# A change to a kernel

A Trainium2 kernel in raw Bass. Each change is traced through the code before it is run; then its result is given, and at the end why.

## The inputs

From the reference program:

~~~python
kernel_name = 'mk_perceiver_d1_seqx_r4_4e488f'
~~~

The reference program's inputs, by name, type and shape:

~~~text
x: float32 [64, 32, 256]
ctx_768: float32 [64, 257, 192]
mask_BxS_bf1: bool [64, 32]
mask_BxS2_bf1: bool [64, 257]
L0_xattn_Wq: float32 [256, 128]
L0_xattn_Wk: float32 [192, 128]
L0_xattn_Wv: float32 [192, 256]
L0_xattn_W_film_in: float32 [256, 512]
L0_xattn_b_film_in: float32 [512]
L0_xattn_W_film_out: float32 [256, 512]
L0_xattn_b_film_out: float32 [512]
L0_xattn_g_norm_in: float32 [256]
L0_xattn_b_norm_in: float32 [256]
L0_xattn_g_norm_out: float32 [256]
L0_xattn_b_norm_out: float32 [256]
L0_xattn_g_ffn: float32 [256]
L0_xattn_b_ffn: float32 [256]
L0_xattn_W1: float32 [256, 1024]
L0_xattn_b1: float32 [1024]
L0_xattn_W2: float32 [1024, 256]
L0_xattn_b2: float32 [256]
L0_xattn_log_dt: float32 [256]
L0_xattn_A_re: float32 [256, 64]
L0_xattn_A_im: float32 [256, 64]
L0_xattn_C_re: float32 [256, 64]
L0_xattn_C_im: float32 [256, 64]
L0_xattn_D_skip: float32 [256]
L0_xattn_mod_gate: float32 []
L0_attn_wq: float32 [256, 256]
L0_attn_wk: float32 [256, 256]
L0_attn_wv: float32 [256, 256]
L0_attn_wo: float32 [256, 256]
L0_ffn_w1: float32 [8, 256, 128]
L0_ffn_b1: float32 [8, 128]
L0_ffn_w2: float32 [8, 128, 256]
L0_ffn_b2: float32 [8, 256]
L0_ffn_centroids: float32 [8, 256]
L0_ffn_w_route: float32 [8, 256]
~~~

## The kernel

This version passes the check below. Parts that the changes do not touch are left out, as marked.

~~~python
from contextlib import ExitStack
import numpy as np
import concourse.bass as bass
from concourse import mybir
from concourse.alu_op_type import AluOpType as ALU
F32 = mybir.dt.float32
I32 = mybir.dt.int32
U8 = mybir.dt.uint8
ACT = mybir.ActivationFunctionType
AXX = mybir.AxisListType.X
ET = mybir.EngineType
NB, T, D = 64, 32, 256
G, DV = 257, 192
H, DH = 4, 32
TOPK, NS = 32, 64
HID, NE = 1024, 8
BT = 128 // T
NT = NB // BT
EPS = 1e-5
SCALE = float(1.0 / np.sqrt(np.float32(DH)))
TAKEN = -3.0e38
MASKED = 1.0e30
MAGIC = 12582912.0
RSQRT0 = float(0x5F3759DF)
TWO_PI = 2 * np.pi
PI_HI = 6.28125
PI_LO = float(TWO_PI - 6.28125)
PI_IN = 3.1415925
WEXP = [0, 1, 2, 3, 4, 5, 6, 7, 8, 16, 24, 0, 8, 16, 24, 1]
NP, NPOW = 11, len(WEXP)
class Tile:
    def __init__(self, base, c):
        self.base, self.c, self.p = base, c, c % 2
        self.static = isinstance(base, int)
        self.n = base + c
    def count(self, per, more):
        if self.static:
            v = per * (self.base + self.c) + more
            return v if v > 0 else None
        return self.base * per + (per * self.c + more)
    def half(self, per, more):
        if self.static:
            v = per * ((self.base + self.c) // 2) + more
            return v if v > 0 else None
        return self.base * (per // 2) + (per * (self.c // 2) + more)
def wait(eng, sem, value):
    if value is not None:
        eng.wait_ge(sem, value)
def wait_apart(eng, sem, value, passed):
    wait(eng, sem, value)
    if value is not None and not isinstance(value, int):
        eng.sem_inc(passed, 1)
def build(nc, d, out):
    with ExitStack() as ctx:
        def sb(name, shape, dt=F32):
            return ctx.enter_context(nc.sbuf_tensor(name, shape, dt))
        def pb(name):
            return ctx.enter_context(nc.psum_tensor(name, [128, 512], F32))
        def sem(name):
            return ctx.enter_context(nc.semaphore(name))
        mask_dram = nc.dram_tensor("mask_scratch", [NT, BT * G], F32, kind="Internal").ap()
        any_dram = nc.dram_tensor("any_scratch", [NB, 1], F32, kind="Internal").ap()
        x_all = sb("x_all", [128, NT, D])
# ... lines 64 to 68 left out
        film1 = sb("film1", [128, 4 * D])
        film2 = sb("film2", [65, 4 * D])
        w1 = sb("w1", [128, 2, HID])
        expw = sb("expw", [128, NPOW, D])
# ... lines 73 to 88 left out
        text_m = sb("text_m", [128, NB])
# ... lines 90 to 95 left out
        ang = sb("ang", [128, 2 * NPOW, D])
        flat = {"ang": ang[:, :, :].rearrange("p a b -> p (a b)")}
        at = {"ang": 0}
        def over(buf, *shape):
            n = int(np.prod(shape))
            v = flat[buf][:, at[buf]:at[buf] + n]
            at[buf] += n
            assert v.shape[1] == n
            if len(shape) == 1:
                return v
            if len(shape) == 2:
                return v.rearrange("p (a b) -> p a b", a=shape[0])
            return v.rearrange("p (a b c) -> p a b c", a=shape[0], b=shape[1])
# ... lines 109 to 115 left out
        prob = sb("prob", [128, BT, G])
# ... lines 117 to 175 left out
        s4 = sb("s4", [128, 4, D])
        s4c = sb("s4c", [128, 8, D])
        s4a = sb("s4a", [128, 2, D])
        uu = sb("uu", [128, 4, D])
        brow = uu[0:65, :, :].rearrange("p a b -> p (a b)")
        logdt = sb("logdt", [128, D])
        phase = sb("phase", [128, 9])
        kern_t = sb("kern_t", [T, D])
        hot = sb("hot", [128, 2 * T - 1])
        one0 = sb("one0", [1, T])
        dskip = sb("dskip", [1, D])
        dft_k = sb("dft_k", [T, 3, 128])
# ... lines 188 to 191 left out
        gin = sb("gin", [128, D])
        bin_ = sb("bin", [128, D])
        mgate = sb("mgate", [128, 1])
        film_t = sb("film_t", [128, D])
# ... lines 196 to 199 left out
        awk = e_w1[:, 0, 2 * D:4 * D].rearrange("p (a b) -> p a b", a=2)
        wvT = e_w1[:, 1, 0:2 * DV].rearrange("p (a b) -> p a b", a=2)
        cent = sb("cent", [NE, D])
        cent2 = ang[0:NE, 0, :]
        cent_s = sb("cent_s", [NE, 1])
        cent_r = sb("cent_r", [NE, 1])
        vm8 = sb("vm8", [NB, G], U8)
        valid = flat["ang"][0:NB, D:D + G]
        vm = sb("vm", [NB, G])
        anyv = sb("anyv", [NB, 3])
        anyb = sb("anyb", [128, NB])
        tm8 = sb("tm8", [128, NB], U8)
        S = [pb("S0"), pb("S1")]
        PA = pb("PA")
        B0, B1 = pb("B0"), pb("B1")
        C0 = pb("C0")
        D0, D1 = pb("D0"), pb("D1")
        names = ("ld_w ld_film ld_s4 ld_cent ld_any scratch_out wk_zero chain_v chain_a chain_g chain_p "
                 "bnx_done rsx_done ldx setup_dt setup_ang setup_mul setup_exp setup_turn setup_red setup_sin setup_prod kt_mm kt_sb kf_mm kf_sb "
                 "film_mm film_sb b1_mm w1_sb b1_sb ld_w2 qkw_mm qkw_sb cent_ss cent_rs cent_n cent_t setup_v ones_set tm_ready "
                 "xln_v xT_mm xT_a qT_mm qT_a qk_mm qk_a sc_mm mr1_v nmax_v exp_a prob_v rsum_v wsel_g am_mm am_a amT_mm amT_a z_mm z_v zT_mm zT_a "
                 "fin_mm xf_v fwd_mm had_v inv_mm y_a y_mm xt_v st0_v rs0_g xtb_g hn_v hT_mm hT_a w1a_mm w1b_mm ga_a gb_a h2_mm xt2_v st1_v rs1_g "
                 "xb_g x1_v st2_v rs2_g xl2_v xT2_mm xT2_a v_mm v_a s_mm nmaxc_v pc_a pt_v r_mm r_a o2_mm x2_v st3_v rs3_g inorm_g "
                 "xl3_v xT3_mm xT3_a lg_mm dots_a nbest_v ed_a gate_v gT_mm gT_a e1a_mm e1b_mm g2a_a g2b_a eo_mm acc_v fin_v bn_v av_v").split()
        s = {n: sem(n) for n in names}
        chains = {n: sem("self_" + n) for n in "tm g0 g1 g2 g3 len bn0 bn1 bn2 bn3 top taken u xhat xf logit best pg rsd yb rsc pn pT".split()}
        passed_v, passed_g = sem("passed_v"), sem("passed_g")
        ld_ctx = [sem("ld_ctx0"), sem("ld_ctx1")]
        st_out = [sem("st_out0"), sem("st_out1")]
        LD_CENT, LD_S4, LD_FILM, LD_W, LD_W2 = 16 * 13, 16 * 14, 16 * 8, 16 * 17, 16 * 3
        LOOP0, LOOPS = 3, (NT - 3) // 2 * 2
        def tiles(base, first):
            return [Tile(base, first - k) if not isinstance(base, int) or 0 <= first - k < NT else None for k in range(4)]
        def next_tile(a):
            return None if not a or (a.static and a.n == NT - 1) else Tile(a.base, a.c + 1)
        def run(engine, step):
            for n in range(1, LOOP0):
                step(*tiles(0, n))
            with nc.Fori(0, LOOPS - 1, 2, engines=(engine,)) as base:
                for n in range(2):
                    step(*tiles(base, LOOP0 + n))
            for n in range(LOOP0 + LOOPS, NT + 3):
                step(*tiles(0, n))
        block = ctx.enter_context(nc.Block())
        @block.sync
        def _(sp):
            def load(dst, src, to):
                sp.dma_start(dst, src).then_inc(s[to], 16)
            for k in range(4):
                load(x_all[:, 4 * k:4 * k + 4, :], d["x"][:, 4 * k:4 * k + 4, :], "ldx")
            load(vm8[:, :], d["vmask"], "ld_cent")
            load(ident[:, :], d["ident"], "ld_cent")
            load(cent[:, :], d["cent"], "ld_cent")
            load(sel[:, :], d["sel"], "ld_cent")
            load(wq[:, :, :], d["Wq"], "ld_cent")
            for h in range(H):
                load(tm8[T * h:T * h + T, :], d["tmaskT"], "ld_cent")
            sp.wait_ge(s["wk_zero"], 1)
            for h in range(H):
                load(wk_pad[DH * h:DH * h + DH, h, :], d["WkT"][DH * h:DH * h + DH, :], "ld_cent")
            load(logdt[:, :], d["log_dt"].broadcast_to([128, D]), "ld_s4")
            for k, n in enumerate(("A_re", "A_im", "C_re", "C_im")):
                for half in range(2):
                    load(s4[NS * half:NS * half + NS, k, :], d[n], "ld_s4")
            load(phase[:, :], d["phase"], "ld_s4")
            load(hot[:, :], d["hot"], "ld_s4")
            load(one0[:, :], d["one0"], "ld_s4")
            load(dskip[:, :], d["D_skip"], "ld_s4")
            load(dft_k[:, :, :], d["dft_k"], "ld_s4")
            sp.wait_ge(s["setup_v"], 1)
            load(mask_dram.rearrange("a (b g) -> (a b) g", b=BT), vm[:, :], "scratch_out")
            load(any_dram, anyv[:, 2:3], "scratch_out")
            sp.wait_ge(s["scratch_out"], 32)
            load(anyb[:, :], any_dram.rearrange("b o -> o b").broadcast_to([128, NB]), "ld_any")
            late_loads = [
# ... lines 275 to 285 left out
            def step(a, b, c, dd):
                if a:
                    wait(sp, s["z_v"], a.count(1, -1))
                    at = ld_ctx[a.p]
                    sp.dma_start(ctx_t1[a.p][:, :, :], d["ctxT1"][a.n]).then_inc(at, 16)
                    sp.dma_start(ctx_t2[a.p][0:64, :, :], d["ctxT2"][a.n]).then_inc(at, 16)
                    sp.dma_start(ctx_t2[a.p][64:65, :, :], mask_dram[a.n].rearrange("(o b g) -> o b g", o=1, b=BT)).then_inc(at, 16)
                    sp.dma_start(ctx_n[a.p][:, :, :, :], d["ctx_n"][a.n]).then_inc(at, 16)
                    for k in range(BT):
                        sp.dma_start(ctx_l[a.p][T * k:T * k + T, :], d["ctx_l"][a.n, k].broadcast_to([T, DV])).then_inc(at, 16)
                if dd:
                    wait(sp, s["fin_v"], dd.count(1, 1))
                    sp.dma_start(out[dd.n], out_sb[dd.p][:, :]).then_inc(st_out[dd.p], 16)
            step(Tile(0, 0), None, None, None)
            for dst, src, to in late_loads:
                load(dst, src, to)
            step(Tile(0, 1), None, None, None)
            sp.wait_ge(s["qkw_mm"], 1)
            load(e_w1[:, :, :], d["e_w1"], "ld_w2")
            sp.wait_ge(s["setup_prod"], 1)
            load(w2, d["W2"], "ld_w2")
            load(e_w2, d["e_w2"], "ld_w2")
            for n in range(1, LOOP0):
# ... lines 309 to 314 left out
            for p in range(2):
                sp.wait_ge(st_out[p], 16 * NT // 2)
        N_CTX = 16 * (4 + BT)
        @block.gpsimd
        def _(pool):
            count = [0]
            def newton(w, h, y, t):
                yield lambda: nc.gpsimd.tensor_scalar(y.bitcast(I32), w.bitcast(I32), -0.5, RSQRT0, ALU.mult, ALU.add)
                for _ in range(3):
                    yield lambda: nc.gpsimd.tensor_scalar(t, y, y, h, ALU.mult, ALU.mult)
                    yield lambda: nc.gpsimd.tensor_scalar(y, t, 1.5, y, ALU.add, ALU.mult)
            def newton_wide(w, y, h, t):
                yield lambda: nc.gpsimd.tensor_scalar(h, w, -0.5, None, ALU.mult)
                yield lambda: nc.gpsimd.tensor_scalar(y.bitcast(I32), w.bitcast(I32), -0.5, RSQRT0, ALU.mult, ALU.add)
                for _ in range(3):
                    yield lambda: nc.gpsimd.tensor_tensor(t, y, y, ALU.mult)
                    yield lambda: nc.gpsimd.tensor_tensor(t, t, h, ALU.mult)
                    yield lambda: nc.gpsimd.tensor_scalar(t, t, 1.5, None, ALU.add)
                    yield lambda: nc.gpsimd.tensor_tensor(y, y, t, ALU.mult)
            def chained(ops, done):
                ops = list(ops)
                for k, op in enumerate(ops):
                    ins = op()
                    if k + 1 < len(ops):
                        ins.then_inc(s["chain_g"], 1)
                        count[0] += 1
                        pool.wait_ge(s["chain_g"], count[0])
                    else:
                        ins.then_inc(s[done], 1)
            nc.gpsimd.memset(wk_pad[:, :, :], 0.0).then_inc(s["wk_zero"], 1)
            pool.wait_ge(s["wk_zero"], 1)
            nc.gpsimd.memset(qk2[64:65, :, :, :], 1.0).then_inc(s["ones_set"], 1)
# ... lines 347 to 357 left out
            def chain(ops, done, name, tile):
                ops = list(ops)
                links = len(ops) - 1
                for k, op in enumerate(ops):
                    ins = op()
                    if k < links:
                        ins.then_inc(chains[name], 1)
                        wait_apart(pool, chains[name], tile.count(links, k + 1), passed_g)
                    else:
                        ins.then_inc(s[done], 1)
            def norm(k, tile):
                wait_apart(pool, s[f"st{k}_v"], tile.count(1, 1), passed_g)
                w, h, y, t = (var_in[k][:, i:i + 1] for i in range(4))
                v = mv[k][:, 1:2]
                chain([lambda: nc.gpsimd.tensor_scalar(h, v, EPS, -0.5, ALU.add, ALU.mult),
                       lambda: nc.gpsimd.tensor_scalar(w, v, EPS, None, ALU.add),
                       *newton(w, h, rstd[k][:, 0:1], t)], f"rs{k}_g", f"g{k}", tile)
            def length(tile):
                w, h, y, t = (var_in[3][:, i:i + 1] for i in range(4))
                v = mv[3][:, 1:2]
                wait_apart(pool, s["rs3_g"], tile.count(1, 1), passed_g)
                chain([lambda: nc.gpsimd.tensor_scalar(h, v, -0.5, None, ALU.mult),
                       *newton(v, h, y, t),
                       lambda: nc.gpsimd.tensor_scalar(t, rstd[3][:, 0:1], w, y, ALU.mult, ALU.mult),
                       lambda: nc.gpsimd.tensor_scalar(inorm[:, :], t, float(D) ** -0.5, 1e12, ALU.mult, ALU.min)], "inorm_g", "len", tile)
            def step(a, b, c, dd):
                def weights(t, q):
                    wait_apart(pool, chains["tm"], t.count(1, 1), passed_g)
                    wait_apart(pool, s["rsum_v"], t.count(2, q + 1), passed_g)
                    wait_apart(pool, s["am_mm"], t.count(1, 0), passed_g)
                    for k in (2 * q, 2 * q + 1):
                        nc.gpsimd.tensor_scalar(wsel[:, k, :], sel[:, :], rsum_row[:, k:k + 1], tm_tile[:, k:k + 1], ALU.mult, ALU.mult).then_inc(s["wsel_g"], 1)
                if b:
                    weights(b, 1)
                if a:
                    wait_apart(pool, s["wsel_g"], a.count(4, 0), passed_g)
                    nc.gpsimd.tensor_copy(tm_tile[:, :], text_m[:, bass.ds(a.n * BT, BT)]).then_inc(chains["tm"], 1)
                if c:
                    wait_apart(pool, s["x1_v"], c.count(1, 0), passed_g)
                    nc.gpsimd.tensor_tensor(xb_c[:, :], x_all[:, c.n, :], bout[:, :], ALU.add).then_inc(s["xb_g"], 1)
                    norm(1, c)
                    norm(2, c)
                if b:
                    norm(0, b)
                    nc.gpsimd.tensor_tensor(xt_b[:, :], xt[:, :], b2[:, :], ALU.add).then_inc(s["xtb_g"], 1)
                if c:
                    norm(3, c)
                    length(c)
                if a:
                    weights(a, 0)
# ... lines 408 to 412 left out
        def _(act):
            A = nc.scalar.activation
            def copy(dst, src, done):
                A(dst, src, ACT.Copy).then_inc(s[done], 1)
            def gelus(dst, half, bank, bias, mm, done, tile):
                wait(act, s[mm], tile.count(1, 1))
                for k in range(4 * half, 4 * half + 4):
                    ins = A(dst[:, k, :], bank[:, 128 * (k % 4):128 * (k % 4) + 128], ACT.Gelu, bias=bias[:, k:k + 1])
                ins.then_inc(s[done], 1)
            def query(a):
                wait(act, s["xT_mm"], a.count(1, 1))
                copy(xT[:, :], PA[:, 0:D], "xT_a")
                wait(act, s["qT_mm"], a.count(1, 1))
                copy(qT[:, :], PA[:, D:D + 128], "qT_a")
            def keyed(a):
                wait(act, s["qk_mm"], a.count(1, 1))
                A(qk1[:, :, :, :].rearrange("p b h t -> p h b t"), S[0][:, :].rearrange("p (h b t) -> p h b t", h=H, b=BT), ACT.Copy)
                A(qk2[0:64, :, :, :].rearrange("p b h t -> p h b t"), S[1][0:64, :].rearrange("p (h b t) -> p h b t", h=H, b=BT), ACT.Copy).then_inc(s["qk_a"], 1)
            def step(a, b, c, dd):
                one = lambda t: t.count(1, 1)
                following = next_tile(a)
                def exps(q):
                    for k in range(2):
                        wait(act, s["mr1_v"], a.count(4, 2 * q + k + 1))
                        A(expo[:, 2 * q + k, :], S[k][:, 0:G], ACT.Exp, bias=nmax[:, 2 * q + k:2 * q + k + 1], scale=SCALE).then_inc(s["exp_a"], 1)
# ... lines 438 to 450 left out
                if dd:
                    wait(act, s["nbest_v"], one(dd))
                    A(e_d[:, :], logit[:, :], ACT.Exp, bias=nbest[:, :]).then_inc(s["ed_a"], 1)
                if b:
                    wait(act, s["zT_mm"], one(b))
                    A(zT1[:, :], PA[:, 256:384], ACT.Copy)
                    A(zT2[0:64, :], PA[0:64, 384:512], ACT.Copy).then_inc(s["zT_a"], 1)
                if dd:
                    wait(act, s["gT_mm"], one(dd))
                    copy(gateT[:, :], PA[0:NE, 0:128], "gT_a")
                    gelus(act2, 0, D1, e_b1, "e1a_mm", "g2a_a", dd)
                if c:
                    wait(act, s["xT2_mm"], one(c))
                    copy(xT2[:, :], C0[:, 0:D], "xT2_a")
                if a:
                    exps(1)
                if c:
                    wait(act, s["v_mm"], one(c))
                    A(xmT[:, :], C0[:, D:2 * D], ACT.Copy)
                    copy(v_c[:, :], C0[:, 0:D], "v_a")
                if b:
                    wait(act, s["inv_mm"], one(b))
                    copy(yb[:, :], B0[:, D:2 * D], "y_a")
                if c:
                    wait(act, s["nmaxc_v"], one(c))
                    A(p_c[:, :], C0[:, D:D + T], ACT.Exp, bias=nmax_c[:, :], accum_out=sum_c[:, :]).then_inc(s["pc_a"], 1)
                if dd:
                    gelus(act2, 1, D0, e_b1, "e1b_mm", "g2b_a", dd)
                if c:
                    wait(act, s["r_mm"], one(c))
                    A(r_c[:, :, :, :].rearrange("p j b t -> p b j t"), C0[:, D:2 * D].rearrange("p (b j t) -> p b j t", b=BT, j=2), ACT.Copy).then_inc(s["r_a"], 1)
                if following:
                    query(following)
                if b:
                    wait(act, s["hT_mm"], one(b))
                    copy(hT[:, :], B0[:, 0:D], "hT_a")
                if following:
                    keyed(following)
                if b:
                    gelus(act1, 0, B1, b1, "w1a_mm", "ga_a", b)
                    gelus(act1, 1, B0, b1, "w1b_mm", "gb_a", b)
            act.wait_ge(s["ld_s4"], LD_S4)
            A(logdt[:, :], logdt[:, :], ACT.Exp).then_inc(s["setup_dt"], 1)
            act.wait_ge(s["setup_ang"], 1)
            for j, power in enumerate(WEXP):
                A(ang[:, j, :], s4a[:, 1, :], ACT.Copy, scale=float(power)).then_inc(s["setup_mul"], 1)
            act.wait_ge(s["setup_mul"], NPOW)
            A(ang[:, NPOW:NPOW + NP, :], ang[:, 0:NP, :], ACT.Identity, scale=1 / TWO_PI, bias=phase[:, 0:1])
            A(ang[:, NPOW + NP:2 * NPOW, :], ang[:, NP:NPOW, :], ACT.Identity, scale=1 / TWO_PI, bias=phase[:, 1:2]).then_inc(s["setup_turn"], 1)
            for j, power in enumerate(WEXP):
                ins = A(expw[:, j, :], s4a[:, 0, :], ACT.Exp, scale=float(power))
            ins.then_inc(s["setup_exp"], 1)
            query(Tile(0, 0))
            keyed(Tile(0, 0))
            step(*tiles(0, 0))
            act.wait_ge(s["setup_red"], 1)
            A(ang[:, 0:NP, :], ang[:, 0:NP, :], ACT.Sin, bias=phase[:, 2:3])
            A(ang[:, NP:NPOW, :], ang[:, NP:NPOW, :], ACT.Sin, bias=phase[:, 3:4]).then_inc(s["setup_sin"], 1)
            act.wait_ge(s["kt_mm"], 1)
            copy(kern_t[:, :], D1[0:T, 0:D], "kt_sb")
            act.wait_ge(s["kf_mm"], 1)
            for k in range(2):
                A(kern_f[:, k, :], D1[:, k * D:(k + 1) * D], ACT.Copy)
# ... lines 514 to 516 left out
        def _(dve):
            V = nc.vector
            n_chain = [0]
            def link(ins):
                ins.then_inc(s["chain_v"], 1)
                n_chain[0] += 1
                dve.wait_ge(s["chain_v"], n_chain[0])
            dve.wait_ge(s["ldx"], 64)
            for t in range(NT):
                V.bn_stats(bn_x[:, t % 2, :], x_all[:, t, :]).then_inc(s["bn_v"], 1)
                dve.wait_ge(s["bn_v"], t + 1)
                ins = V.bn_aggr(mean_x[:, t, :], bn_x[:, t % 2, :])
            ins.then_inc(s["bnx_done"], 1)
            dve.wait_ge(s["ld_cent"], LD_CENT)
            link(V.tensor_copy(valid, vm8[:, :]))
            V.tensor_scalar(vm[:, :], valid, MASKED, -MASKED, ALU.mult, ALU.add)
            link(V.reduce_max(anyv[:, 0:1], valid, AXX))
            link(V.reciprocal(anyv[:, 1:2], anyv[:, 0:1]))
            V.tensor_tensor(anyv[:, 2:3], anyv[:, 0:1], anyv[:, 1:2], ALU.mult).then_inc(s["setup_v"], 1)
            link(V.tensor_tensor(cent2[:, :], cent[:, :], cent[:, :], ALU.mult))
            V.reduce_sum(cent_s[:, :], cent2[:, :], AXX).then_inc(s["cent_ss"], 1)
            dve.wait_ge(s["setup_dt"], 1)
            V.tensor_tensor(s4a[:, 0, :], logdt[:, :], s4[:, 0, :], ALU.mult)
            V.tensor_tensor(s4a[:, 1, :], logdt[:, :], s4[:, 1, :], ALU.mult).then_inc(s["setup_ang"], 1)
            dve.wait_ge(s["ld_any"], 16)
            link(V.tensor_copy(text_m[:, :], tm8[:, :]))
            V.scalar_tensor_tensor(text_m[:, :], text_m[:, :], 1.0 / H, anyb[:, :], ALU.mult, ALU.mult).then_inc(s["tm_ready"], 1)
            dve.wait_ge(s["rsx_done"], 1)
            def setup_late():
                dve.wait_ge(s["setup_turn"], 1)
                turn = ang[:, NPOW:2 * NPOW, :]
                link(V.tensor_scalar(turn, turn, MAGIC, -MAGIC, ALU.add, ALU.add))
                link(V.scalar_tensor_tensor(ang[:, 0:NPOW, :], turn, -PI_HI, ang[:, 0:NPOW, :], ALU.mult, ALU.add))
                link(V.scalar_tensor_tensor(ang[:, 0:NPOW, :], turn, -PI_LO, ang[:, 0:NPOW, :], ALU.mult, ALU.add))
                V.tensor_scalar(ang[:, 0:NP, :], ang[:, 0:NP, :], phase[:, 5:6], phase[:, 6:7], ALU.min, ALU.max)
                V.tensor_scalar(ang[:, NP:NPOW, :], ang[:, NP:NPOW, :], phase[:, 7:8], phase[:, 8:9], ALU.min, ALU.max).then_inc(s["setup_red"], 1)
                dve.wait_ge(s["ld_film"], LD_FILM)
                dve.wait_ge(s["film_mm"], 1)
                for rows, f_in, f_out, dst in ((slice(0, 128), B0, B1, film1), (slice(0, 64), D0, D1, film2)):
                    V.scalar_tensor_tensor(dst[rows, 0:D], f_in[rows, 0:D], mgate[rows, :], gin[rows, :], ALU.mult, ALU.mult)
                    link(V.scalar_tensor_tensor(film_t[rows, :], f_in[rows, 0:D], mgate[rows, :], bin_[rows, :], ALU.mult, ALU.mult))
                    V.scalar_tensor_tensor(dst[rows, D:2 * D], f_in[rows, D:2 * D], mgate[rows, :], film_t[rows, :], ALU.mult, ALU.add)
                    link(V.tensor_scalar(dst[rows, 2 * D:4 * D], f_out[rows, :], mgate[rows, :], None, ALU.mult))
                r = slice(64, 65)
                link(V.tensor_scalar(brow2[r, 0:D], brow[r, 0:D], mgate[r, :], 1.0, ALU.mult, ALU.add))
                V.tensor_tensor(film2[r, 0:D], brow2[r, 0:D], gin[r, :], ALU.mult)
                link(V.tensor_tensor(brow2[r, D:2 * D], brow2[r, 0:D], bin_[r, :], ALU.mult))
                V.scalar_tensor_tensor(film2[r, D:2 * D], brow[r, D:2 * D], mgate[r, :], brow2[r, D:2 * D], ALU.mult, ALU.add)
                V.tensor_scalar(film2[r, 2 * D:3 * D], brow[r, 2 * D:3 * D], mgate[r, :], 1.0, ALU.mult, ALU.add)
                V.tensor_scalar(film2[r, 3 * D:4 * D], brow[r, 3 * D:4 * D], mgate[r, :], None, ALU.mult).then_inc(s["film_sb"], 1)
                dve.wait_ge(s["setup_exp"], 1)
                dve.wait_ge(s["setup_sin"], 1)
                link(V.tensor_tensor(expw[:, :, :], expw[:, :, :], ang[:, 0:NPOW, :], ALU.mult))
                lo, hi = slice(0, NS), slice(NS, 2 * NS)
                wr, wi = s4c[:, 0, :], s4c[:, 1, :]
                V.tensor_scalar(s4c[lo, 0, :], expw[lo, 1, :], -1.0, None, ALU.add)
                V.tensor_scalar(s4c[hi, 0, :], expw[hi, NPOW - 1, :], -1.0, None, ALU.add)
# ... lines 574 to 600 left out
                link(tt(expw[:, 11:15, :], expw[:, 11:15, :], wide(t3, 4), ALU.mult))
                link(tt(uu[:, :, :], uu[:, :, :], expw[:, 11:15, :], ALU.add))
                for k in range(4):
                    ins = tt(ang[:, 8 * k:8 * k + 8, :], expw[:, 0:8, :], uu[:, k, :].rearrange("p (o b) -> p o b", o=1).broadcast_to([128, 8, D]), ALU.mult)
                ins.then_inc(s["setup_prod"], 1)
                dve.wait_ge(s["b1_mm"], 1)
                V.tensor_tensor(b1[:, :], B0[:, 0:HID // 128], b1raw[:, :], ALU.add)
                for k in range(2):
                    V.tensor_scalar(w1[:, k, :], w1[:, k, :], gffn[:, k:k + 1], None, ALU.mult)
                dve.wait_ge(s["qkw_mm"], 1)
                V.tensor_scalar(qk_w[:, :, :].rearrange("p a b -> p (a b)"), C0[:, :], 0.25, None, ALU.mult)
                dve.wait_ge(s["cent_rs"], 1)
                link(V.tensor_scalar(cent_r[:, :], cent_r[:, :], 1e12, None, ALU.min))
                V.tensor_scalar(cent[:, :], cent[:, :], cent_r[:, :], None, ALU.mult).then_inc(s["cent_n"], 1)
                dve.wait_ge(s["cent_t"], 1)
                V.tensor_copy(route[:, :, NE:2 * NE], B1[:, 0:2 * NE].rearrange("p (a b) -> p a b", a=2)).then_inc(s["qkw_sb"], 1)
                dve.wait_ge(s["kf_sb"], 1)
            def stats(k, src, tile, done):
                V.bn_stats(bn[k][:, :], src).then_inc(chains[f"bn{k}"], 1)
                wait_apart(dve, chains[f"bn{k}"], tile.count(1, 1), passed_v)
                V.bn_aggr(mv[k][:, :], bn[k][:, :]).then_inc(s[done], 1)
            def norm_input(t):
                V.tensor_scalar(xln[t.p][:, :], x_all[:, t.n, :], mean_x[:, t.n, 0:1], rs_x[:, 0, bass.ds(t.n, 1)], ALU.subtract, ALU.mult).then_inc(s["xln_v"], 1)
                V.tensor_scalar(xhat[t.p][:, :], x_all[:, t.n, :], mean_x[:, t.n, 0:1], rs_x[:, 1, bass.ds(t.n, 1)], ALU.subtract, ALU.mult).then_inc(chains["xhat"], 1)
            TOP_AT = ((0, 2, 6, 8), (4, 10, 12, 14))
            def step(a, b, c, dd):
                one = lambda t: t.count(1, 1)
                following = next_tile(a)
                def maxima(a, q):
                    for k in range(2):
                        wait_apart(dve, s["sc_mm"], a.count(4, 2 * q + k + 1), passed_v)
                        V.max(top[:, 2 * q + k, 0:8], S[k][:, 0:G]).then_inc(chains["top"], 1)
                    wait(dve, chains["top"], a.count(16, TOP_AT[q][0] + 2))
                    V.tensor_scalar(nmax[:, 2 * q:2 * q + 2], top[:, 2 * q:2 * q + 2, 0], -SCALE, None, ALU.mult).then_inc(s["nmax_v"], 1)
                def take(a, q):
                    for k in range(2):
                        V.match_replace(work[:, 2 * q + k, :], top[:, 2 * q + k, 0:8], S[k][:, 0:G], TAKEN).then_inc(s["mr1_v"], 1)
                def top8(a, q, r8):
                    find8(a, q, r8)
                    take8(a, q, r8)
                def find8(a, q, r8):
                    for k in range(2):
                        if r8 == 1:
                            wait_apart(dve, s["mr1_v"], a.count(4, 2 * q + k + 1), passed_v)
                        else:
                            wait_apart(dve, chains["taken"], a.count(12, 6 * q + 2 * (r8 - 2) + k + 1), passed_v)
                        V.max(top[:, 2 * q + k, 8 * r8:8 * r8 + 8], work[:, 2 * q + k, :]).then_inc(chains["top"], 1)
                def take8(a, q, r8):
                    for k in range(2):
                        wait_apart(dve, chains["top"], a.count(16, TOP_AT[q][r8] + k + 1), passed_v)
                        V.match_replace(work[:, 2 * q + k, :], top[:, 2 * q + k, 8 * r8:8 * r8 + 8], work[:, 2 * q + k, :], TAKEN).then_inc(chains["taken"], 1)
                def probs(a, q):
                    wait(dve, s["am_mm"], a.count(1, 0))
                    for k in range(2):
                        wait(dve, chains["taken"], a.count(12, 6 * q + 4 + k + 1))
                        wait(dve, s["exp_a"], a.count(4, 2 * q + k + 1))
                        V.scalar_tensor_tensor(prob[:, 2 * q + k, :], work[:, 2 * q + k, :], TAKEN, expo[:, 2 * q + k, :], ALU.is_equal, ALU.mult,
                                               accum_out=psum_row[:, 2 * q + k:2 * q + k + 1]).then_inc(s["prob_v"], 1)
                    wait(dve, s["prob_v"], a.count(4, 2 * q + 2))
                    wait(dve, s["wsel_g"], a.count(4, 2 * q - 2))
                    V.reciprocal(rsum_row[:, 2 * q:2 * q + 2], psum_row[:, 2 * q:2 * q + 2]).then_inc(s["rsum_v"], 1)
# ... lines 662 to 667 left out
                            V.scalar_tensor_tensor(acc[0][:, :], bank, gate[:, 0:1], x2[dd.p][:, :], ALU.mult, ALU.add).then_inc(s["acc_v"], 1)
                        elif k == 1:
                            V.tensor_scalar(acc[1][:, :], bank, gate[:, 1:2], None, ALU.mult).then_inc(s["acc_v"], 1)
# ... lines 671 to 673 left out
                                V.scalar_tensor_tensor(acc[k % 2][:, :], bank, gate[:, k:k + 1], acc[k % 2][:, :], ALU.mult, ALU.add).then_inc(s["acc_v"], 1)
                            else:
                                V.tensor_tensor(acc[0][:, :], bank, acc[0][:, :], ALU.add).then_inc(s["acc_v"], 1)
                if dd:
                    wait(dve, s["rs3_g"], one(dd))
                    V.tensor_scalar(xl3[:, :], x2[dd.p][:, :], mv[3][:, 0:1], rstd[3][:, 0:1], ALU.subtract, ALU.mult).then_inc(s["xl3_v"], 1)
# ... lines 680 to 703 left out
                    V.tensor_scalar(nbest[:, :], best[:, 0:1], -1.0, None, ALU.mult).then_inc(s["nbest_v"], 1)
# ... lines 705 to 724 left out
                    V.tensor_scalar(gate[:, :], pg[:, :], rsum_d[:, :], None, ALU.mult).then_inc(s["gate_v"], 1)
# ... lines 726 to 758 left out
                if b:
# ... lines 760 to 762 left out
                    wait(dve, chains["yb"], b.count(2, 1))
                    V.tensor_tensor(yb[:, :], yb[:, :], B1[:, D:2 * D], ALU.add).then_inc(chains["yb"], 1)
                if b:
                    wait(dve, chains["yb"], b.count(2, 2))
# ... lines 767 to 798 left out
                if dd:
                    wait(dve, s["acc_v"], dd.count(NE + 1, NE + 1))
                    wait(dve, st_out[dd.p], dd.half(16, 0))
                    V.tensor_tensor(out_sb[dd.p][:, :], acc[0][:, :], acc[1][:, :], ALU.add).then_inc(s["fin_v"], 1)
            norm_input(Tile(0, 0))
            step(*tiles(0, 0))
            setup_late()
            run(ET.DVE, step)
        @block.tensor
        def _(pe):
            MM, TR = nc.tensor.matmul, nc.tensor.transpose
            def transposes(dst, src, done):
                for k in range(2):
                    ins = TR(dst[:, 128 * k:128 * k + 128], src[:, 128 * k:128 * k + 128], ident[:, :])
                ins.then_inc(s[done], 1)
            def transposed(a):
                wait(pe, s["xln_v"], a.count(1, 1))
                transposes(PA, xln[a.p], "xT_mm")
            def query(a):
                wait(pe, s["xT_a"], a.count(1, 1))
                for k in range(2):
                    ins = MM(PA[:, D:D + 128], wq[:, k, :], xT[:, 128 * k:128 * k + 128], start=k == 0, stop=k == 1)
                ins.then_inc(s["qT_mm"], 1)
            def keyed(a):
                wait(pe, s["qT_a"], a.count(1, 1))
                wait(pe, s["mr1_v"], a.count(4, 0))
                wait(pe, s["exp_a"], a.count(4, 0))
                for h in range(H):
                    MM(S[0][:, 128 * h:128 * h + 128], wk_pad[:, h, 0:128], qT[:, :], start=True, stop=True)
                    ins = MM(S[1][0:64, 128 * h:128 * h + 128], wk_pad[:, h, 128:DV], qT[:, :], start=True, stop=True)
                ins.then_inc(s["qk_mm"], 1)
            def step(a, b, c, dd):
                one = lambda t: t.count(1, 1)
                following = next_tile(a)
                def scores(k):
                    wait(pe, s["qk_a"], one(a))
                    if k == 0:
                        pe_ctx = a.half(N_CTX, N_CTX)
                        wait(pe, ld_ctx[a.p], pe_ctx)
                    if k >= 2:
                        wait(pe, s["mr1_v"], a.count(4, k - 1))
                        wait(pe, s["exp_a"], a.count(4, k - 1))
                    bank = S[k % 2]
                    MM(bank[:, 0:G], qk1[:, k, :, :].rearrange("p h t -> p (h t)"), ctx_t1[a.p][:, k, :], start=True, stop=False)
                    MM(bank[:, 0:G], qk2[:, k, :, :].rearrange("p h t -> p (h t)"), ctx_t2[a.p][:, k, :], start=False, stop=True).then_inc(s["sc_mm"], 1)
                def wide(half, bank, w, xs, done, ms=range(4)):
                    for m in ms:
                        at = 128 * (4 * half + m)
                        for k in range(2):
                            ins = MM(bank[:, 128 * m:128 * m + 128], w[:, k, at:at + 128], xs[:, 128 * k:128 * k + 128], start=k == 0, stop=k == 1)
                    if done:
                        ins.then_inc(s[done], 1)
# ... lines 851 to 864 left out
                def down(half):
                    wait(pe, s[("ga_a", "gb_a")[half]], one(c))
                    for k in range(4 * half, 4 * half + 4):
                        ins = MM(B1[:, 0:D], act1[:, k, :], w2[:, k, :], start=k == 0, stop=k == HID // 128 - 1)
                    if half == 1:
                        ins.then_inc(s["h2_mm"], 1)
# ... lines 871 to 978 left out
                if following:
                    if dd:
                        wait(pe, s["gT_a"], one(dd))
                    transposed(following)
                if dd:
# ... lines 984 to 996 left out
                if b:
                    wait(pe, s["hT_a"], one(b))
                    wide(0, B1, w1, hT, "w1a_mm")
                    wide(1, B0, w1, hT, "w1b_mm")
            pe.wait_ge(s["ld_cent"], LD_CENT)
            pe.wait_ge(s["ones_set"], 2)
            transposed(Tile(0, 0))
            query(Tile(0, 0))
            keyed(Tile(0, 0))
            step(*tiles(0, 0))
            pe.wait_ge(s["ld_film"], LD_FILM)
            for rows, m, (f_in, f_out) in ((slice(0, 128), 128, (B0, B1)), (slice(128, 192), 64, (D0, D1))):
                for f, bank in enumerate((f_in, f_out)):
                    for k in range(2):
                        ins = MM(bank[0:m, :], wvT[:, k, rows], wff[:, k, f * 512:f * 512 + 512], start=k == 0, stop=k == 1)
            ins.then_inc(s["film_mm"], 1)
            pe.wait_ge(s["ld_w"], LD_W)
            for m in range(2):
                for k in range(2):
                    ins = MM(C0[:, m * D:m * D + D], awq[:, k, 128 * m:128 * m + 128], awk[:, k, :], start=k == 0, stop=k == 1)
            ins.then_inc(s["qkw_mm"], 1)
            pe.wait_ge(s["film_sb"], 1)
            for m in range(HID // 128):
                for k in range(2):
                    ins = MM(B0[:, m:m + 1], w1[:, k, 128 * m:128 * m + 128], bffn[:, k:k + 1], start=k == 0, stop=k == 1)
            ins.then_inc(s["b1_mm"], 1)
            pe.wait_ge(s["setup_prod"], 1)
            for lag in range(T):
                MM(D1[0:T, 0:D], hot[:, T - 1 - lag:2 * T - 1 - lag], ang[:, lag, :], start=lag == 0, stop=False)
            MM(D1[0:T, 0:D], one0[:, :], dskip[:, :], start=False, stop=True).then_inc(s["kt_mm"], 1)
            pe.wait_ge(s["cent_n"], 1)
            for k in range(2):
                ins = TR(B1[:, NE * k:NE * k + NE], cent[:, 128 * k:128 * k + 128], ident[0:NE, 0:NE])
            ins.then_inc(s["cent_t"], 1)
            pe.wait_ge(s["kt_sb"], 1)
            for k, bank in enumerate((D1[:, 0:D], D1[:, D:2 * D], D0[:, 0:D])):
                ins = MM(bank, dft_k[:, k, :], kern_t[:, :], start=True, stop=True)
            ins.then_inc(s["kf_mm"], 1)
            pe.wait_ge(s["kf_sb"], 1)
            pe.wait_ge(s["qkw_sb"], 1)
            pe.wait_ge(s["ld_w2"], LD_W2)
            run(ET.PE, step)
def _constants():
# ... lines 1040 to 1042 left out
    C, S = np.cos(ph), -np.sin(ph)
# ... lines 1044 to 1048 left out
    half = np.repeat([0.0, 1.0], NS)
    hot = np.zeros((128, 2 * T - 1), f)
    hot[:, T - 1] = 2.0
    one0 = np.zeros((1, T), f)
    one0[0, 0] = 1.0
    mask = np.kron(eye, np.ones((T, T)))
    return {
        "ident": np.eye(128, dtype=f),
        "sel": np.tile(np.eye(T, dtype=f), (H, 1)),
# ... lines 1058 to 1060 left out
        "dft_k": np.stack([np.tile(m.T, (1, BT)) for m in fk], 1).astype(f),
# ... lines 1062 to 1067 left out
def kernel(**inputs):
# ... lines 1069 to 1104 left out
    aps = {k[3:]: nc.dram_tensor(k, v.shape, mybir.dt.from_np(v.dtype), kind="ExternalInput").ap() for k, v in arrays.items()}
    out = nc.dram_tensor("out", (NT, 128, D), F32, kind="ExternalOutput").ap()
# ... lines 1107 to 1110 left out
~~~

## The check

Each version is built for the chip and then run in the instruction-level simulator with its race detector on. The run must end, and the outputs must be finite and agree with the reference within bounds. A version can fail by a data race, a semaphore race, a deadlock, NaN or inf, wrong values, a read of memory that it has not written, or a refusal by the build. The simulator fills memory that was never written with NaN and refuses most reads of bytes that still belong to an earlier tile.

## Change 1, to the kernel above

~~~diff
--- before.py
+++ after.py
@@ -200,11 +200,11 @@
         awk = e_w1[:, 0, 2 * D:4 * D].rearrange("p (a b) -> p a b", a=2)
         wvT = e_w1[:, 1, 0:2 * DV].rearrange("p (a b) -> p a b", a=2)
         cent = sb("cent", [NE, D])
-        cent2 = ang[0:NE, 0, :]
+        cent2 = prob[0:NE, 0, 0:D]
         cent_s = sb("cent_s", [NE, 1])
         cent_r = sb("cent_r", [NE, 1])
         vm8 = sb("vm8", [NB, G], U8)
-        valid = flat["ang"][0:NB, D:D + G]
+        valid = prob[0:NB, 1, :]
         vm = sb("vm", [NB, G])
         anyv = sb("anyv", [NB, 3])
         anyb = sb("anyb", [128, NB])
@@ -214,19 +214,20 @@
         B0, B1 = pb("B0"), pb("B1")
         C0 = pb("C0")
         D0, D1 = pb("D0"), pb("D1")
-        names = ("ld_w ld_film ld_s4 ld_cent ld_any scratch_out wk_zero chain_v chain_a chain_g chain_p "
-                 "bnx_done rsx_done ldx setup_dt setup_ang setup_mul setup_exp setup_turn setup_red setup_sin setup_prod kt_mm kt_sb kf_mm kf_sb "
-                 "film_mm film_sb b1_mm w1_sb b1_sb ld_w2 qkw_mm qkw_sb cent_ss cent_rs cent_n cent_t setup_v ones_set tm_ready "
+        names = ("ld_w ld_film ld_s4 ld_cent ld_any scratch_out ld_dt wk_zero chain_v chain_g  "
+                 "bnx_done rsx_done setup_dt setup_ang setup_mul setup_exp setup_turn setup_red setup_sin setup_prod kt_mm kt_sb kf_mm kf_sb "
+                 "film_mm film_sb b1_mm ld_w2 qkw_mm qkw_sb cent_ss cent_rs cent_n cent_t setup_v ones_set tm_ready "
                  "xln_v xT_mm xT_a qT_mm qT_a qk_mm qk_a sc_mm mr1_v nmax_v exp_a prob_v rsum_v wsel_g am_mm am_a amT_mm amT_a z_mm z_v zT_mm zT_a "
                  "fin_mm xf_v fwd_mm had_v inv_mm y_a y_mm xt_v st0_v rs0_g xtb_g hn_v hT_mm hT_a w1a_mm w1b_mm ga_a gb_a h2_mm xt2_v st1_v rs1_g "
                  "xb_g x1_v st2_v rs2_g xl2_v xT2_mm xT2_a v_mm v_a s_mm nmaxc_v pc_a pt_v r_mm r_a o2_mm x2_v st3_v rs3_g inorm_g "
-                 "xl3_v xT3_mm xT3_a lg_mm dots_a nbest_v ed_a gate_v gT_mm gT_a e1a_mm e1b_mm g2a_a g2b_a eo_mm acc_v fin_v bn_v av_v").split()
+                 "xl3_v xT3_mm xT3_a lg_mm dots_a nbest_v ed_a gate_v gT_mm gT_a e1a_mm e1b_mm g2a_a g2b_a eo_mm acc_v fin_v bn_v ").split()
         s = {n: sem(n) for n in names}
         chains = {n: sem("self_" + n) for n in "tm g0 g1 g2 g3 len bn0 bn1 bn2 bn3 top taken u xhat xf logit best pg rsd yb rsc pn pT".split()}
         passed_v, passed_g = sem("passed_v"), sem("passed_g")
+        ld_x = [sem(f"ld_x{k}") for k in range(4)]
         ld_ctx = [sem("ld_ctx0"), sem("ld_ctx1")]
         st_out = [sem("st_out0"), sem("st_out1")]
-        LD_CENT, LD_S4, LD_FILM, LD_W, LD_W2 = 16 * 13, 16 * 14, 16 * 8, 16 * 17, 16 * 3
+        LD_DT, LD_CENT, LD_S4, LD_FILM, LD_W, LD_W2 = 16 * 6, 16 * 13, 16 * 8, 16 * 8, 16 * 17, 16 * 3
         LOOP0, LOOPS = 3, (NT - 3) // 2 * 2
         def tiles(base, first):
             return [Tile(base, first - k) if not isinstance(base, int) or 0 <= first - k < NT else None for k in range(4)]
@@ -245,8 +246,13 @@
         def _(sp):
             def load(dst, src, to):
                 sp.dma_start(dst, src).then_inc(s[to], 16)
+            load(logdt[:, :], d["log_dt"].broadcast_to([128, D]), "ld_dt")
+            for k in range(2):
+                for half in range(2):
+                    load(s4[NS * half:NS * half + NS, k, :], d[("A_re", "A_im")[k]], "ld_dt")
+            load(phase[:, :], d["phase"], "ld_dt")
             for k in range(4):
-                load(x_all[:, 4 * k:4 * k + 4, :], d["x"][:, 4 * k:4 * k + 4, :], "ldx")
+                sp.dma_start(x_all[:, 4 * k:4 * k + 4, :], d["x"][:, 4 * k:4 * k + 4, :]).then_inc(ld_x[k], 16)
             load(vm8[:, :], d["vmask"], "ld_cent")
             load(ident[:, :], d["ident"], "ld_cent")
             load(cent[:, :], d["cent"], "ld_cent")
@@ -257,15 +263,6 @@
             sp.wait_ge(s["wk_zero"], 1)
             for h in range(H):
                 load(wk_pad[DH * h:DH * h + DH, h, :], d["WkT"][DH * h:DH * h + DH, :], "ld_cent")
-            load(logdt[:, :], d["log_dt"].broadcast_to([128, D]), "ld_s4")
-            for k, n in enumerate(("A_re", "A_im", "C_re", "C_im")):
-                for half in range(2):
-                    load(s4[NS * half:NS * half + NS, k, :], d[n], "ld_s4")
-            load(phase[:, :], d["phase"], "ld_s4")
-            load(hot[:, :], d["hot"], "ld_s4")
-            load(one0[:, :], d["one0"], "ld_s4")
-            load(dskip[:, :], d["D_skip"], "ld_s4")
-            load(dft_k[:, :, :], d["dft_k"], "ld_s4")
             sp.wait_ge(s["setup_v"], 1)
             load(mask_dram.rearrange("a (b g) -> (a b) g", b=BT), vm[:, :], "scratch_out")
             load(any_dram, anyv[:, 2:3], "scratch_out")
@@ -297,12 +294,19 @@
                     wait(sp, s["fin_v"], dd.count(1, 1))
                     sp.dma_start(out[dd.n], out_sb[dd.p][:, :]).then_inc(st_out[dd.p], 16)
             step(Tile(0, 0), None, None, None)
+            for k, n in enumerate(("C_re", "C_im")):
+                for half in range(2):
+                    load(s4[NS * half:NS * half + NS, 2 + k, :], d[n], "ld_s4")
+            load(hot[:, :], d["hot"], "ld_s4")
+            load(one0[:, :], d["one0"], "ld_s4")
+            load(dskip[:, :], d["D_skip"], "ld_s4")
+            load(dft_k[:, :, :], d["dft_k"], "ld_s4")
             for dst, src, to in late_loads:
                 load(dst, src, to)
             step(Tile(0, 1), None, None, None)
             sp.wait_ge(s["qkw_mm"], 1)
             load(e_w1[:, :, :], d["e_w1"], "ld_w2")
-            sp.wait_ge(s["setup_prod"], 1)
+            sp.wait_ge(s["setup_prod"], 4)
             load(w2, d["W2"], "ld_w2")
             load(e_w2, d["e_w2"], "ld_w2")
             for n in range(1, LOOP0):
@@ -489,7 +493,7 @@
                 if b:
                     gelus(act1, 0, B1, b1, "w1a_mm", "ga_a", b)
                     gelus(act1, 1, B0, b1, "w1b_mm", "gb_a", b)
-            act.wait_ge(s["ld_s4"], LD_S4)
+            act.wait_ge(s["ld_dt"], LD_DT)
             A(logdt[:, :], logdt[:, :], ACT.Exp).then_inc(s["setup_dt"], 1)
             act.wait_ge(s["setup_ang"], 1)
             for j, power in enumerate(WEXP):
@@ -507,7 +511,7 @@
             A(ang[:, 0:NP, :], ang[:, 0:NP, :], ACT.Sin, bias=phase[:, 2:3])
             A(ang[:, NP:NPOW, :], ang[:, NP:NPOW, :], ACT.Sin, bias=phase[:, 3:4]).then_inc(s["setup_sin"], 1)
             act.wait_ge(s["kt_mm"], 1)
-            copy(kern_t[:, :], D1[0:T, 0:D], "kt_sb")
+            copy(kern_t[:, :], PA[0:T, 0:D], "kt_sb")
             act.wait_ge(s["kf_mm"], 1)
             for k in range(2):
                 A(kern_f[:, k, :], D1[:, k * D:(k + 1) * D], ACT.Copy)
@@ -521,8 +525,12 @@
                 ins.then_inc(s["chain_v"], 1)
                 n_chain[0] += 1
                 dve.wait_ge(s["chain_v"], n_chain[0])
-            dve.wait_ge(s["ldx"], 64)
+            dve.wait_ge(s["setup_dt"], 1)
+            V.tensor_tensor(s4a[:, 0, :], logdt[:, :], s4[:, 0, :], ALU.mult)
+            V.tensor_tensor(s4a[:, 1, :], logdt[:, :], s4[:, 1, :], ALU.mult).then_inc(s["setup_ang"], 1)
             for t in range(NT):
+                if t % 4 == 0:
+                    dve.wait_ge(ld_x[t // 4], 16)
                 V.bn_stats(bn_x[:, t % 2, :], x_all[:, t, :]).then_inc(s["bn_v"], 1)
                 dve.wait_ge(s["bn_v"], t + 1)
                 ins = V.bn_aggr(mean_x[:, t, :], bn_x[:, t % 2, :])
@@ -535,14 +543,7 @@
             V.tensor_tensor(anyv[:, 2:3], anyv[:, 0:1], anyv[:, 1:2], ALU.mult).then_inc(s["setup_v"], 1)
             link(V.tensor_tensor(cent2[:, :], cent[:, :], cent[:, :], ALU.mult))
             V.reduce_sum(cent_s[:, :], cent2[:, :], AXX).then_inc(s["cent_ss"], 1)
-            dve.wait_ge(s["setup_dt"], 1)
-            V.tensor_tensor(s4a[:, 0, :], logdt[:, :], s4[:, 0, :], ALU.mult)
-            V.tensor_tensor(s4a[:, 1, :], logdt[:, :], s4[:, 1, :], ALU.mult).then_inc(s["setup_ang"], 1)
-            dve.wait_ge(s["ld_any"], 16)
-            link(V.tensor_copy(text_m[:, :], tm8[:, :]))
-            V.scalar_tensor_tensor(text_m[:, :], text_m[:, :], 1.0 / H, anyb[:, :], ALU.mult, ALU.mult).then_inc(s["tm_ready"], 1)
-            dve.wait_ge(s["rsx_done"], 1)
-            def setup_late():
+            def reduce_angles():
                 dve.wait_ge(s["setup_turn"], 1)
                 turn = ang[:, NPOW:2 * NPOW, :]
                 link(V.tensor_scalar(turn, turn, MAGIC, -MAGIC, ALU.add, ALU.add))
@@ -550,23 +551,29 @@
                 link(V.scalar_tensor_tensor(ang[:, 0:NPOW, :], turn, -PI_LO, ang[:, 0:NPOW, :], ALU.mult, ALU.add))
                 V.tensor_scalar(ang[:, 0:NP, :], ang[:, 0:NP, :], phase[:, 5:6], phase[:, 6:7], ALU.min, ALU.max)
                 V.tensor_scalar(ang[:, NP:NPOW, :], ang[:, NP:NPOW, :], phase[:, 7:8], phase[:, 8:9], ALU.min, ALU.max).then_inc(s["setup_red"], 1)
+            def film_bias():
                 dve.wait_ge(s["ld_film"], LD_FILM)
-                dve.wait_ge(s["film_mm"], 1)
-                for rows, f_in, f_out, dst in ((slice(0, 128), B0, B1, film1), (slice(0, 64), D0, D1, film2)):
-                    V.scalar_tensor_tensor(dst[rows, 0:D], f_in[rows, 0:D], mgate[rows, :], gin[rows, :], ALU.mult, ALU.mult)
-                    link(V.scalar_tensor_tensor(film_t[rows, :], f_in[rows, 0:D], mgate[rows, :], bin_[rows, :], ALU.mult, ALU.mult))
-                    V.scalar_tensor_tensor(dst[rows, D:2 * D], f_in[rows, D:2 * D], mgate[rows, :], film_t[rows, :], ALU.mult, ALU.add)
-                    link(V.tensor_scalar(dst[rows, 2 * D:4 * D], f_out[rows, :], mgate[rows, :], None, ALU.mult))
                 r = slice(64, 65)
                 link(V.tensor_scalar(brow2[r, 0:D], brow[r, 0:D], mgate[r, :], 1.0, ALU.mult, ALU.add))
                 V.tensor_tensor(film2[r, 0:D], brow2[r, 0:D], gin[r, :], ALU.mult)
                 link(V.tensor_tensor(brow2[r, D:2 * D], brow2[r, 0:D], bin_[r, :], ALU.mult))
                 V.scalar_tensor_tensor(film2[r, D:2 * D], brow[r, D:2 * D], mgate[r, :], brow2[r, D:2 * D], ALU.mult, ALU.add)
                 V.tensor_scalar(film2[r, 2 * D:3 * D], brow[r, 2 * D:3 * D], mgate[r, :], 1.0, ALU.mult, ALU.add)
-                V.tensor_scalar(film2[r, 3 * D:4 * D], brow[r, 3 * D:4 * D], mgate[r, :], None, ALU.mult).then_inc(s["film_sb"], 1)
+                V.tensor_scalar(film2[r, 3 * D:4 * D], brow[r, 3 * D:4 * D], mgate[r, :], None, ALU.mult)
+            def film_weights():
+                dve.wait_ge(s["film_mm"], 1)
+                for rows, f_in, f_out, dst in ((slice(0, 128), B0, B1, film1), (slice(0, 64), D0, D1, film2)):
+                    V.scalar_tensor_tensor(dst[rows, 0:D], f_in[rows, 0:D], mgate[rows, :], gin[rows, :], ALU.mult, ALU.mult)
+                    link(V.scalar_tensor_tensor(film_t[rows, :], f_in[rows, 0:D], mgate[rows, :], bin_[rows, :], ALU.mult, ALU.mult))
+                    V.scalar_tensor_tensor(dst[rows, D:2 * D], f_in[rows, D:2 * D], mgate[rows, :], film_t[rows, :], ALU.mult, ALU.add)
+                    ins = V.tensor_scalar(dst[rows, 2 * D:4 * D], f_out[rows, :], mgate[rows, :], None, ALU.mult)
+                ins.then_inc(s["film_sb"], 1)
+            def kernel_terms():
+                dve.wait_ge(s["ld_s4"], LD_S4)
                 dve.wait_ge(s["setup_exp"], 1)
                 dve.wait_ge(s["setup_sin"], 1)
                 link(V.tensor_tensor(expw[:, :, :], expw[:, :, :], ang[:, 0:NPOW, :], ALU.mult))
+                dve.wait_ge(s["film_mm"], 1)
                 lo, hi = slice(0, NS), slice(NS, 2 * NS)
                 wr, wi = s4c[:, 0, :], s4c[:, 1, :]
                 V.tensor_scalar(s4c[lo, 0, :], expw[lo, 1, :], -1.0, None, ALU.add)
@@ -601,8 +608,8 @@
                 link(tt(expw[:, 11:15, :], expw[:, 11:15, :], wide(t3, 4), ALU.mult))
                 link(tt(uu[:, :, :], uu[:, :, :], expw[:, 11:15, :], ALU.add))
                 for k in range(4):
-                    ins = tt(ang[:, 8 * k:8 * k + 8, :], expw[:, 0:8, :], uu[:, k, :].rearrange("p (o b) -> p o b", o=1).broadcast_to([128, 8, D]), ALU.mult)
-                ins.then_inc(s["setup_prod"], 1)
+                    tt(ang[:, 8 * k:8 * k + 8, :], expw[:, 0:8, :], wide(uu[:, k, :], 8), ALU.mult).then_inc(s["setup_prod"], 1)
+            def other_weights():
                 dve.wait_ge(s["b1_mm"], 1)
                 V.tensor_tensor(b1[:, :], B0[:, 0:HID // 128], b1raw[:, :], ALU.add)
                 for k in range(2):
@@ -800,9 +807,17 @@
                     wait(dve, s["acc_v"], dd.count(NE + 1, NE + 1))
                     wait(dve, st_out[dd.p], dd.half(16, 0))
                     V.tensor_tensor(out_sb[dd.p][:, :], acc[0][:, :], acc[1][:, :], ALU.add).then_inc(s["fin_v"], 1)
+            dve.wait_ge(s["rsx_done"], 1)
             norm_input(Tile(0, 0))
+            dve.wait_ge(s["ld_any"], 16)
+            link(V.tensor_copy(text_m[:, :], tm8[:, :]))
+            V.scalar_tensor_tensor(text_m[:, :], text_m[:, :], 1.0 / H, anyb[:, :], ALU.mult, ALU.mult).then_inc(s["tm_ready"], 1)
+            reduce_angles()
             step(*tiles(0, 0))
-            setup_late()
+            film_bias()
+            kernel_terms()
+            film_weights()
+            other_weights()
             run(ET.DVE, step)
         @block.tensor
         def _(pe):
@@ -1015,15 +1030,17 @@
                 for k in range(2):
                     ins = MM(C0[:, m * D:m * D + D], awq[:, k, 128 * m:128 * m + 128], awk[:, k, :], start=k == 0, stop=k == 1)
             ins.then_inc(s["qkw_mm"], 1)
+            pe.wait_ge(s["qT_a"], 2)
+            for lag in range(T):
+                if lag % 8 == 0:
+                    pe.wait_ge(s["setup_prod"], lag // 8 + 1)
+                MM(PA[0:T, 0:D], hot[:, T - 1 - lag:2 * T - 1 - lag], ang[:, lag, :], start=lag == 0, stop=False)
+            MM(PA[0:T, 0:D], one0[:, :], dskip[:, :], start=False, stop=True).then_inc(s["kt_mm"], 1)
             pe.wait_ge(s["film_sb"], 1)
             for m in range(HID // 128):
                 for k in range(2):
                     ins = MM(B0[:, m:m + 1], w1[:, k, 128 * m:128 * m + 128], bffn[:, k:k + 1], start=k == 0, stop=k == 1)
             ins.then_inc(s["b1_mm"], 1)
-            pe.wait_ge(s["setup_prod"], 1)
-            for lag in range(T):
-                MM(D1[0:T, 0:D], hot[:, T - 1 - lag:2 * T - 1 - lag], ang[:, lag, :], start=lag == 0, stop=False)
-            MM(D1[0:T, 0:D], one0[:, :], dskip[:, :], start=False, stop=True).then_inc(s["kt_mm"], 1)
             pe.wait_ge(s["cent_n"], 1)
             for k in range(2):
                 ins = TR(B1[:, NE * k:NE * k + NE], cent[:, 128 * k:128 * k + 128], ident[0:NE, 0:NE])
~~~

### Trace

1. The diff, hunk by hunk.
 - `cent2` and `valid` move from `ang` to `prob[0:8, 0, 0:256]` and `prob[0:64, 1, :]`.
 - Names `chain_a chain_p ldx w1_sb b1_sb av_v` go. `ld_dt` and four `ld_x` come, with new LD_DT and LD_S4.
 - SP loads logdt, A_re, A_im and phase first. x gets one semaphore per quarter. The C rows, hot, one0, dskip and dft_k go after the first context loads. The w2 load waits setup_prod 4.
 - ACT waits `ld_dt`, and kern_t is copied from PA rather than D1.
 - DVE: s4a first, per-quarter x waits, `setup_late` split into five functions, text_m after `norm_input`, angle reduction before step 0, film weights after the kernel terms, four setup_prod increments.
 - PE: the kernel-tap matmuls go to PA, before film_sb, with stepped waits and a wait on qT_a 2.

2. Load totals. ld_dt gets 1 (logdt) + 2×2 (A_re, A_im) + 1 (phase) = 6, and LD_DT is 16·6. ld_s4 gets 2×2 (C_re, C_im) + 4 = 8, and LD_S4 is 16·8. ld_cent still gets 5 + 4 + 4 = 13. Each waiter waits for the full total, so the Trainium skill's DMA page (only the full increment means that all data landed) is respected. Each `ld_x[k]` carries one DMA and is waited at 16 when t = 0, 4, 8, 12, before `x_all[:, t, :]` is read; NT = 16, so four quarters cover it.

3. Do all readers of the moved loads have an order? DVE reads logdt and s4 rows 0 and 1 after `setup_dt`, which ACT raises after `ld_dt` 96. Phase is read by ACT after that wait, and by DVE after `setup_turn`. Rows 2 and 3 of s4 are read in the kernel terms, now after `dve.wait_ge(s["ld_s4"], LD_S4)`. PE reads hot only after setup_prod ≥ 1, which DVE raises after that wait; one0 and dskip come later still, and dft_k after kt_sb. Every reader is behind its load.

4. Does `prob` hold anything when `valid` and `cent2` use it? `valid` fills 64×257 of one row of [128, 4, 257], and `cent2` is 8×256 of row 0, so both fit. `link` waits before vm, reduce_max and reduce_sum read them. The first prob write in `probs` is on DVE, much later, behind waits on `taken` and `exp_a`. DVE is strict FIFO, and those waits depend on later work of DVE itself. The move is also needed: setup_ang is now raised first, so ACT may write `ang` while `valid` is live.

5. Does the reordered start form a cycle? ACT: ld_dt, setup_dt, setup_ang, multiplications, setup_turn, setup_exp, query(0). DVE: setup_dt, setup_ang, x statistics, setup_v, cent_ss, rsx_done, norm_input(0), ld_any, tm_ready, setup_turn, step 0. SP raises ld_any after setup_v. PE's transposed(0) needs xln_v, which needs rsx_done. The one hazard is Pool waiting tm_ready before raising rsx_done, since DVE now waits rsx_done before raising tm_ready; Pool's lines 347 to 357 are left out and cannot be checked. tm_ready is meant for text_m, which rsx_done has no printed reason to need.

6. Reduction before step 0. `setup_turn` covers both Identity writes of the second half, and the multiplications were covered by setup_mul 16. ACT's Sin comes after setup_red. Stage a ran in step 0 while `ang` held live angles before the change too, since ACT filled it before query(0); prob, now borrowed, is drained before step 0.

7. PA as the tap bank. In step 0 PE writes tile 1's xT to PA[:, 0:256] and its q to PA[:, 256:384]; ACT copies both out. `pe.wait_ge(s["qT_a"], 2)`: ACT has raised it once for tile 0 and once for tile 1, after xT_a. ACT's third raise needs step 1, behind kt_mm, so the value is exactly 2. ACT's query for tile 1 precedes its wait for setup_red, so no cycle. start=True at lag 0 clears the bank's bits, and no other group is open there. The next printed PE write to PA is in `run`, after kf_sb, which ACT raises after copying kern_t. The bank has no concurrent reader among the printed lines.

8. Stepped waits: lag 0 waits 1, lag 8 waits 2, lag 16 waits 3, lag 24 waits 4. The DVE loop writes ang blocks 0-7, 8-15, 16-23, 24-31 in the same order, one increment each. lag 31 reads ang[31], in block 3. SP waits 4 before loading w2 and e_w2, where the single increment used to follow the last product; equal strength. `wide` is called with `wide(t3, 4)` nearby; its definition is left out, but `wide(uu[:, k, :], 8)` has the same form.

9. Film banks now live longer: B0, B1, D0, D1 hold film products until film_weights. Does PE overwrite one? After film_mm it writes C0 (qkw), PA (taps), then waits film_sb, and only then writes B0 (b1), B1 (cent) and D1/D0 (kf). That explains the move out of D1. DVE reaches film_weights after the kernel terms, which need film_mm and setup_sin; PE's taps need qT_a 2 and setup_prod, the latter raised earlier. No cycle.

10. film_bias drops the film_mm wait. It reads brow (row 64 of `uu`) behind LD_FILM, and writes film2 row 64 and brow2. Could brow2 overlap an operand of the film matmuls? Its definition is in left-out lines, so nothing is assumed. The kernel terms overwrite uu later, behind their own `link` waits, and a film_mm wait was added before the s4c writes.

11. The dropped `link` in film_weights. Trip two rewrites film_t[0:64] after trip one's third instruction read it, with one instruction between. This is write-after-read on DVE, whose queue is strict FIFO; the Vector page warns about read-after-write, and film_t's own read-after-write keeps its link. film_sb on the last instruction follows film_bias and trip one on the same queue.

12. Removed names: no printed line after the diff uses them, and the semaphore count falls by one (six out, five in). Left-out lines cannot be checked, but removal of several unused names reads as a cleanup.

13. Weighing. No printed line fails. The riskiest new access is the taps' write to PA, closed by `pe.wait_ge(s["qT_a"], 2)` before and kf_sb after. Residual doubt rests on Pool's order of tm_ready and rsx_done, and on brow2's location. The forecast is a pass.

Verdict before the run: it passes the check (chance of passing: 83 in 100).

### Result

The version failed with a data race.

~~~text
RaceCondition: Single-core race (core 0)
WRITE(film_t) without proper synchronization with prior op READ(film_t) which is DVE instruction #126, but this WRITE is only synchronized with DVE instructions through #125.
Prior Instruction I-1909 : DVE TensorScalarPtr wait:S[chain_v]>=21 out=[dt.float32@film1_set+256:[[1024, 128], [1, 256]]] in=[dt.float32@B0_set+256:[[512, 128], [1, 256]], dt.float32@mgate_set:[[1, 128], [1, 1]], dt.float32@film_t_set:[[256, 128], [1, 256]]] op0=AluOpType.mult reverse0=False op1=AluOpType.add reverse1=False apply_transpose=False is_tensor_scalar_addr=False is_scalar_tensor_tensor=True is_tensor_tensor_scan=False negate_second_output=False 
Current Instruction I-1912 : DVE TensorScalarPtr out=[dt.float32@film_t_set:[[256, 64], [1, 256]]] in=[dt.float32@D0_set:[[512, 64], [1, 256]], dt.float32@mgate_set:[[1, 64], [1, 1]], dt.float32@bin_set:[[256, 64], [1, 256]]] op0=AluOpType.mult reverse0=False op1=AluOpType.mult reverse1=False apply_transpose=False is_tensor_scalar_addr=False is_scalar_tensor_tensor=True is_tensor_tensor_scan=False negate_second_output=False  update:S[chain_v]++1
~~~

## Trying a fix

The message names two DVE instructions of `film_weights`. Prior I-1909, DVE instruction #126, reads film_t on 128 partitions to write film1 from column 256; it carries no increment. Current I-1912 writes film_t on 64 partitions from D0, in the second trip. The latest wait between them is the one before I-1909, for chain_v 21, raised by the first trip's film_t write; it covers DVE through #125. The change turned the first trip's closing `link(V.tensor_scalar(...))` into a bare `ins =`, so nothing waits past #125. Step 11 saw this write after read and trusted queue order, which the check does not accept. A repair must wait for #126 before film_t is rewritten. A link on the reader does this in both trips and leaves the last instruction free for film_sb. No other printed place shows the slip.

~~~diff
--- before.py
+++ after.py
@@ -566,5 +566,5 @@
                     V.scalar_tensor_tensor(dst[rows, 0:D], f_in[rows, 0:D], mgate[rows, :], gin[rows, :], ALU.mult, ALU.mult)
                     link(V.scalar_tensor_tensor(film_t[rows, :], f_in[rows, 0:D], mgate[rows, :], bin_[rows, :], ALU.mult, ALU.mult))
-                    V.scalar_tensor_tensor(dst[rows, D:2 * D], f_in[rows, D:2 * D], mgate[rows, :], film_t[rows, :], ALU.mult, ALU.add)
+                    link(V.scalar_tensor_tensor(dst[rows, D:2 * D], f_in[rows, D:2 * D], mgate[rows, :], film_t[rows, :], ALU.mult, ALU.add))
                     ins = V.tensor_scalar(dst[rows, 2 * D:4 * D], f_out[rows, :], mgate[rows, :], None, ALU.mult)
                 ins.then_inc(s["film_sb"], 1)
~~~

The new link makes DVE wait for the film_t read before trip two begins, so the rewrite is ordered. Its own counter supplies the value, so later chain_v waits stay exact, and the wait depends only on DVE, so no cycle arises. film_sb remains on the last instruction. What is left is a fault hidden behind the first, in other_weights, the tap matmuls in PA or unprinted aliases; the printed waits cover those, so a pass is likely. Chance of passing: 87 in 100.

The patched version passed the check.

The run confirms that the added link closes the reported race and that no other fault shows in the check; the patched version was not run on a chip. The patch cures the fault that the check reports. It also makes the next DVE instruction wait for the `film_t` read, and its second-trip wait protects no rewrite in the loop. The forecast's "the printed waits cover those" includes "unprinted aliases", which was a guess at left-out lines.

## Why change 1 failed

The deciding rule comes from the message: program order on DVE does not count as synchronization for a write after a read; a wait on a completion or an explicit drain must stand between them. Before the change, the wait in `link(V.tensor_scalar(dst[rows, 2 * D:4 * D], ...))` stood before trip two.

Chip (not run): likely only the checker objects. The Trainium skill's PSUM page calls the queue strict FIFO; its Vector page adds that an op that is not held starts earlier, but its measured hazard is read-after-write, which stays linked.

The trace in hindsight. Step 11 went wrong. It found the exact pair, "Trip two rewrites film_t[0:64] after trip one's third instruction read it", then closed it with "write-after-read on DVE, whose queue is strict FIFO". That assumed the race detector accepts queue order for a write after a read. The FIFO statement concerns the engine; the check is a race detector. The printed code showed the stricter practice: Pool waits on `wsel_g`, which its own reads of `tm_tile` raise, before it rewrites `tm_tile`, and the removed link ended trip one before `film_t` was reused.

Step 11 also miscounts: two instructions stand between, the `tensor_scalar` and trip two's first `scalar_tensor_tensor`, as ids 1909 and 1912 confirm. Step 13 then said "No printed line fails" and did not list this pair among the doubts.

The two doubts it did list, the order of `tm_ready` and `rsx_done` and the place of `brow2`, are unchanged in the patched version, so neither failed in the simulator.

To carry over. When a change drops a completion wait between loop trips on one engine, check every scratch buffer the next trip rewrites: this race detector demands an explicit drain or an awaited completion of the earlier read, or of a later compute instruction on that queue, as the removed link gave, even on the in-order Vector queue.
